# A change to a kernel

A Trainium2 kernel in raw Bass. Each change is traced through the code before it is run; then its result is given, and at the end why.

## The inputs

From the reference program:

~~~python
kernel_name = 'mk_flamingo_gated_d4_seqx_r8_8a6472'
~~~

The reference program's inputs, by name, type and shape:

~~~text
x: float32 [4, 512, 128]
ctx_1024: float32 [4, 77, 128]
mask_BxSxS2_bk0: bool [4, 512, 77]
mask_Bx1x1xS2_bf1: bool [4, 1, 1, 77]
g_xattn: float32 [4]
g_ffn: float32 [4]
L0_xattn_Wq: float32 [128, 128]
L0_xattn_bq: float32 [128]
L0_xattn_Wk: float32 [128, 128]
L0_xattn_bk: float32 [128]
L0_xattn_Wv: float32 [128, 128]
L0_xattn_bv: float32 [128]
L0_xattn_Wo: float32 [128, 128]
L0_xattn_bo: float32 [128]
L0_ffn_router_w: float32 [128, 8]
L0_ffn_router_b: float32 [8]
L0_ffn_expert_w: float32 [8, 128, 128]
L0_ffn_expert_b: float32 [8, 128]
L1_xattn_Wq: float32 [128, 128]
L1_xattn_Wk: float32 [128, 128]
L1_xattn_Wv: float32 [128, 128]
L1_xattn_gq: float32 [128]
L1_xattn_bq: float32 [128]
L1_xattn_gk: float32 [128]
L1_xattn_bk: float32 [128]
L1_xattn_gv: float32 [128]
L1_xattn_bv: float32 [128]
L1_ffn_gate_w: float32 [8, 128]
L1_ffn_wg: float32 [8, 512, 128]
L1_ffn_bg: float32 [8, 512]
L1_ffn_wi: float32 [8, 512, 128]
L1_ffn_bi: float32 [8, 512]
L1_ffn_wo: float32 [8, 128, 512]
L1_ffn_bo: float32 [8, 128]
L2_xattn_Wq: float32 [128, 1024]
L2_xattn_bq: float32 [1024]
L2_xattn_Wk: float32 [128, 1024]
L2_xattn_bk: float32 [1024]
L2_xattn_Wv: float32 [128, 1024]
L2_xattn_bv: float32 [1024]
L2_xattn_Wo: float32 [1024, 128]
L2_xattn_bo: float32 [128]
L2_ffn_g1: float32 [128]
L2_ffn_Wq: float32 [128, 128]
L2_ffn_Wdkv: float32 [128, 64]
L2_ffn_Wuk: float32 [64, 128]
L2_ffn_Wuv: float32 [64, 128]
L2_ffn_Wo: float32 [128, 128]
L2_ffn_g2: float32 [128]
L2_ffn_gate_w: float32 [128, 8]
L2_ffn_w1: float32 [8, 128, 256]
L2_ffn_w2: float32 [8, 256, 128]
L3_xattn_w_q: float32 [128, 128]
L3_xattn_b_q: float32 [128]
L3_xattn_w_k: float32 [128, 128]
L3_xattn_b_k: float32 [128]
L3_xattn_w_v: float32 [128, 128]
L3_xattn_b_v: float32 [128]
L3_xattn_w_o: float32 [128, 128]
L3_xattn_b_o: float32 [128]
L3_ffn_Wp1: float32 [128, 128]
L3_ffn_bp1: float32 [128]
L3_ffn_Wp2: float32 [128, 8]
L3_ffn_bp2: float32 [8]
L3_ffn_W1: float32 [8, 128, 256]
L3_ffn_b1: float32 [8, 256]
L3_ffn_W2: float32 [8, 256, 128]
L3_ffn_b2: float32 [8, 128]
L3_ffn_Wo: float32 [128, 128]
L3_ffn_bo: float32 [128]
~~~

## The kernel

This version passes the check below. Parts that the changes do not touch are left out, as marked.

~~~python
import numpy as np
import concourse.bass as bass
from concourse import mybir
from contextlib import ExitStack
F32 = mybir.dt.float32
BF16 = mybir.dt.bfloat16
F16 = mybir.dt.float16
I32 = mybir.dt.int32
U8 = mybir.dt.uint8
ALU = mybir.AluOpType
ACT = mybir.ActivationFunctionType
AX = mybir.AxisListType
B, S, D = 4, 512, 128
KEYS = 77
H, HD = 16, 8
HD2 = 64
P = 128
TB = S // P
NT = B * TB
HK = H * KEYS
RG = 4
GK = H // RG * KEYS
CK = B * KEYS
NC = -(-HK // P)
LAST = HK - (NC - 1) * P
# ... lines 26 to 49 left out
X0, F0, X1, F1, X2, MLA, MOE, X3, F3 = range(9)
KV1 = 2
ROUNDS = {X0: 1, F0: 1, X1: 2, F1: 1, X2: 1, MLA: 2, MOE: 1, X3: 1, F3: 1}
TURNED = {X0: 1, F0: 1, X1: 2, F1: 1, X2: 1, MLA: 1, MOE: 1, X3: 1, F3: 1}
def before(table, s, kv):
    return sum(B * table[i] for i in range(s)) + (kv if s > X1 else 0)
ROUND0 = {s: before(ROUNDS, s, KV1) + (KV1 if s == X1 else 0) for s in range(9)}
TURN0 = {s: before(TURNED, s, KV1) + (KV1 if s == X1 else 0) + (B - 1 if s == X0 else 0) for s in range(9)}
X_NEW = {X0: NT, F0: NT, X1: NT, F1: 2 * B, X2: NT, MLA: B, MOE: NT * E, X3: B + NT, F3: B}
XNEW0 = {s: 2 + sum(X_NEW[i] for i in range(s)) for s in range(10)}
LAYER = {X0: 0, X1: 1, X2: 2, X3: 3}
KV_PS0 = {X0: 0, X1: 2, X2: 3, X3: 3 + H}
KV_SB0 = {X0: 0, X3: 2}
FOLD = {X0: 0, X1: 1, X3: 2}
WARM = {MLA: 18, MOE: 10, F3: 10}
FOLDS = 3 * H
# ... lines 66 to 79 left out
VROW = H * 2 * VE
VCOLS = TB * VROW + 2 * (16 - VE)
def extra(k):
    for name, every, offset, first, count in (("keys", 16, -20, 1, B), ("queries", 16, -18, 1, B), ("values", 16, -6, 0, B),
                                              ("turn", 4, -3, 0, QUADS), ("out", 8, 15, 0, UNITS),
                                              ("mix", 16, 24, 0, B), ("write", 16, 27, 0, B)):
        n, rest = divmod(k - offset, every)
        if rest == 0 and first <= n < count:
            return name, n
    return None
def side_turn(h):
    return 2 * (h - 2) if h < 4 else 4 * (h - 3)
def side_query(h):
    return side_turn(h) + (1 if h < 4 else 2)
def side_piece(p):
    return 5 + 2 * p if p < 2 * (HALVES - 4) else 4 + 2 * (HALVES - 4) + p
STEPS = range(-LEAD, 16 * B + 12)
# ... lines 97 to 102 stand in the diff
        self.n = k if g is None else g * u + k
        self.group = k // TB if g is None else (g + k // TB if u == TB else None)
    def slot(self, m):
        return self.k % m
def skewed_loop(eng, steps, total, unroll):
    deep = max(lag for _, lag in steps)
    turns = (total - deep) // unroll
    t = 0
    while t < total + deep:
        if t == deep and turns > 1:
            with eng.Fori(0, turns) as g:
                for i in range(unroll):
                    for f, lag in steps:
                        f(Tile(g, unroll, t + i - lag))
            t += turns * unroll
        else:
# ... lines 119 to 129 left out
GROUPS = {
    "a": [("ident", P), ("hm", H), ("hg", H // RG), ("desc", E), ("gates", 8), ("ctxT", CK),
# ... lines 132 to 135 left out
    "c": [("2wqT", 8 * D), ("2wk", 8 * D), ("2wv", 8 * D), ("2wo", 8 * D), ("2b", 24), ("2bo", D), ("2cm", KEYS)],
# ... lines 137 to 150 left out
def build(nc, x_in, packed, w_ffn1, w_moe, w_mla, split2, w_ffn3, rope, mask1, mask3, normed1, sums1, out):
    ctx = ExitStack()
    with ctx:
# ... lines 154 to 158 left out
        def w(name, rows=P):
            a, n = PLACE[name]
            return W[0:rows, a:a + n]
# ... lines 162 to 167 left out
        KBD = sb("KBD", [P, B, HK])
        KBG = KBD[:, :, :].rearrange("p b n -> p (b n)")[:, 0:B * GK].rearrange("p (b n) -> p b n", b=B)
        VW = sb("VW", [P, B, NC, D])
        VBD = sb("VBD", [P, HK])
        att = sb("att", [P, 4, HK])
        PT = sb("PT", [P, 2, NC, P])
        C = sb("C", [P, B * HK])
        U = sb("U", [P, E * EXPERT])
        mask_u8 = sb("mask_u8", [P, NT * KEYS], U8)
        mask3_u8 = sb("mask3_u8", [P, CK], U8)
        identb = sb("identb", [P, P], BF16)
        cmaskb = sb("cmaskb", [P, HK], BF16)
# ... lines 180 to 188 left out
        mx = sb("mx", [P, 2, H])
        rs = sb("rs", [P, 2, H])
        ri = sb("ri", [P, 2, H])
        rec = sb("rec", [P, TB, RG, 2])
# ... lines 193 to 197 left out
        att_flat = att[:, :, :].rearrange("p a n -> p (a n)")
        wT_s = att_flat[:, 2 * HK:2 * HK + P]
        bias_rows = [C[:, 3 * HK:3 * HK + S], C[:, 4096 + SLOTS * E:4096 + SLOTS * E + S]]
        weighted = C[:, 2048:2048 + NT * D].rearrange("p (t d) -> p t d", d=D)
        wT_c = PT[0:E, 0, 0:TB, :]
        G = att[:, :, :].rearrange("p a n -> p (a n)")[:, 0:12 * NT * E].rearrange("p (k t e) -> p k t e", k=12, e=E)
        xn_at = (xn_s, PT[:, 1, 4:8, :])
        VBD_at = (VBD[:, :], att[:, 3, :])
        VBD0_at = VBD_at + (C[:, HK:2 * HK], C[:, 2 * HK:3 * HK])
        mask3_f = att[:, 1, 0:CK]
        KBD_rows = KBD[:, :, :].rearrange("p b n -> p (b n)")
        kT_s = att[:, 0, 0:CK]
        vT_s = PT[:, 0, 0:4, :].rearrange("p c n -> p (c n)")[:, 0:CK]
        kA_s = att[:, 0, 2 * CK:3 * CK]
        kB_s = att[:, 0, 3 * CK:4 * CK]
        kT2_at = PLACE["0wq"][0]
        kT2 = [W[:, kT2_at + c * CK:kT2_at + (c + 1) * CK] for c in range(H // 2 - 1)] + [mask_u8[:, :].bitcast(F32)]
        vT2 = [KBD_rows[:, NT * ROW + c * CK:NT * ROW + (c + 1) * CK] for c in range(H // 2)]
        VWT = U[:, 4096:4096 + B * HK].rearrange("p (b n) -> p b n", b=B)
# ... lines 217 to 227 left out
        lanes = C[:, 0:K2 * NT * P // 2].bitcast(BF16).rearrange("p (n l) -> p n l", l=P)
        entries = VW_flat[:, 0:K2 * NT * 3 * SLOTS // 2].bitcast(BF16).rearrange("p (n q j) -> p n q j", n=K2 * NT, q=3)
        back = (FT[:, :].rearrange("p (t d) -> p t d", d=D),
                U[:, 9100:9100 + NT * D].rearrange("p (t d) -> p t d", d=D))
        sg1 = FT[:, 0:2 * HID1].rearrange("p (a n) -> p a n", a=2)
        hh1 = FT[:, 2 * HID1:4 * HID1].rearrange("p (a n) -> p a n", a=2)
        chosen1 = att[:, :, :].rearrange("p a n -> p (a n)")[:, 12 * NT * E:12 * NT * E + 2 * EXPERT]\
            .rearrange("p (a n) -> p a n", a=2)
        fits = VBD[:, 0:E * NT].rearrange("p (e t) -> p e t", e=E)
        ranks = VBD[:, E * NT:2 * E * NT].rearrange("p (e t) -> p e t", e=E)
        rk = VBD[:, 2 * E * NT:2 * E * NT + 5 * K2 * NT].rearrange("p (k n) -> p k n", k=5)
        rkb = VBD[:, 840:840 + 3 * K2 * NT // 2].bitcast(BF16).rearrange("p (k n) -> p k n", k=3)
        laneb = VBD[:, 900:900 + P // 2].bitcast(BF16)
        tileb = VBD[:, 964:964 + (SLOTS + 1) // 2].bitcast(BF16)
        weight = VBD[:, 984:984 + RING]
        counts = VBD[:, 512:512 + 4 * E].rearrange("p (k e) -> p k e", k=4)
        plan = VBD[:, 544:544 + 3 * SLOTS].rearrange("p (q j) -> p q j", q=3)
        src_row, dst_row, owner = (VBD[:, 704 + k * SLOTS:704 + (k + 1) * SLOTS].bitcast(I32) for k in range(3))
# ... lines 246 to 252 stand in the diff
        o_s = C[:, B * S:2 * B * S].rearrange("p (t d) -> p t d", d=D)
        oT_s = C[:, 2 * B * S:2 * B * S + S]
        unused = (C[:, 2 * B * S + S:2 * B * S + S + S // 2].bitcast(BF16), U[:, 8192 + S:8192 + S + S // 2].bitcast(BF16))
        oT = U[:, 8192:8192 + S]
        stack_at = (W[:, PLACE["2wqT"][0]:PLACE["2wqT"][0] + HOLD * 2 * S], U[:, 4096:4096 + HOLD * 2 * S])
        keys, queries = (a.bitcast(BF16).rearrange("p (r g n) -> p r g n", r=HOLD, g=WAYS) for a in stack_at)
        w_q = U[:, 11264:11264 + P]
        w_uk = U[0:LAT, 11264 + P:11264 + 2 * P]
        chosen_row = U[:, 11264 + 2 * P:11264 + 2 * P + WAYS]
        spare_at = PLACE["0we"][0]
        k_rest, q_rest = W[:, spare_at:spare_at + S], W[:, spare_at + S:spare_at + 2 * S]
        k_pieces, q_pieces = (a.bitcast(BF16).rearrange("p (i n) -> p i n", i=PIECES)
                              for a in (W[:, spare_at + 2 * S:spare_at + 2 * S + PIECES * S // 2], VBD[:, 0:PIECES * S // 2]))
        negT = VBD[:, 768:768 + S // 2].bitcast(BF16)
        nm = VBD[:, 1024:1024 + 2 * WAYS * TB].rearrange("p (a g i) -> p a g i", a=2, g=WAYS)
        nm_pieces = VBD[:, 1056:1056 + TB * 32].bitcast(BF16).rearrange("p (a i r) -> p a i r", a=2, i=TB)
# ... lines 269 to 275 left out
        sel = att[:, 0:2, 0:SEL]
        hh3 = att_flat[:, 2 * HK:2 * HK + 2 * J2 * S].rearrange("p (a f n) -> p a f n", a=2, f=J2)
        bo3 = att_flat[:, 2 * HK + 2 * J2 * S + 6 * B * E:2 * HK + 2 * J2 * S + 6 * B * E + D]
        G3 = att_flat[:, 2 * HK + 2 * J2 * S:2 * HK + 2 * J2 * S + 6 * B * E].rearrange("p (k b e) -> p k b e", k=6, e=E)
        wide = PT[:, :, 0:E, :]
        hsum = PT[:, :, E, :]
        ps = ctx.enter_context(nc.psum_tensor("ps", [P, 8, BANK], F32))
        flat = ps[:, :, :].rearrange("p b n -> p (b n)")
# ... lines 284 to 297 left out
        y_set, nb_set, tables_set, scratch = sem("y_set"), sem("nb_set"), sem("tables_set"), sem("scratch")
# ... lines 299 to 302 left out
        staged, scores, scores_read, rowmax, shifted = map(sem, ("q_staged", "scores", "scores_read", "rowmax", "shifted"))
# ... lines 304 to 330 left out
        CREDITS = [(turned, B), (turned_sb, B), (q_ps, B - 1), (q_sb, B - 1), (vw_ps, 4), (vw_sb, 3), (up_ps, 2), (silu, 2), (down_ps, 4),
                   (x_new, 2), (scores, 2), (scores_read, 1), (shifted, 1), (expd, 2), (probs, 2), (probsT_ps, 6),
                   (probsT, 3), (attn_out, 2)]
        def tiles_before(s):
            return LAYER[s] * NT
# ... lines 336 to 343 left out
        def tok(b, i, n=1):
            return bass.ds(b * TB + i, n)
        def cols(b, n=S):
            return bass.ds(b * n, n)
        def batch(t, b):
            v = t[:, bass.ds(b, 1)]
            return v.rearrange("p b n -> p (b n)") if len(v.shape) == 3 else v.rearrange("p b c n -> p (b c n)")
        def heads(a):
            return a.rearrange("p (h k) -> p h k", k=KEYS)
        def by_group(a):
            return a.rearrange("p (g h k) -> p g h k", g=RG, k=KEYS)
        def group_scores(s):
            if s == X2:
                return heads(flat[:, 0:HK])
            return ps[:, 0:RG, 0:GK].rearrange("p g (h k) -> p g h k", k=KEYS)
        def over_group_keys(a):
            return a.rearrange("p (g h) -> p g h", g=RG).unsqueeze(3).to_broadcast([P, RG, H // RG, KEYS])
        def over_keys(a):
            return a.unsqueeze(2).to_broadcast([P, H, KEYS])
        def fold_of(u):
            if u < H:
                return u, 2
            pair, rest = divmod(u - H, 4)
# ... lines 367 to 369 left out
        def folded(u):
            h, k = fold_of(u)
            return (KBD[:, :, :], C[:, :].rearrange("p (b n) -> p b n", b=B), VWT)[k][:, :, h * KEYS:(h + 1) * KEYS]
        def attended(s, t):
            return ps[:, 6 + t.slot(2), 0:D] if s == X2 else ps[:, 7, t.slot(2) * D:(t.slot(2) + 1) * D]
# ... lines 375 to 385 left out
        def _(sp):
# ... lines 387 to 395 left out
            for g in "bcde":
                a, z = WIDTH[g]
                load(W[:, a:z], packed[:, a:z], g)
                if g == "b":
                    load(mask_u8[:, :].rearrange("p (t k) -> p t k", k=KEYS),
                         mask1.bitcast(U8).rearrange("(t p k) -> p t k", p=P, k=KEYS), "b")
# ... lines 402 to 407 left out
            for b in range(B):
                for a in range(K2):
                    rows = bass.ds(a * NT * P + b * S, S)
# ... lines 411 to 449 left out
        def _(pe):
            mm = pe.matmul
            ident = w("ident")
# ... lines 453 to 457 left out
            def turn(nth, rounds, rows=P, s=None, b=0):
# ... lines 459 to 462 left out
                for i in range(TB):
                    src = xn1[:, b * TB + i, 0:D] if s in (F0, F1) else xn_at[nth % 2][0:rows, i, :]
                    t = pe.transpose(ps[:, bank, i * rows:(i + 1) * rows], src, ident[0:rows, 0:rows])
# ... lines 466 to 472 left out
                    keep_warm(WARM[s])
                for b in range(B + ahead):
                    if b < B:
                        if b == 0 and ahead:
                            pe.wait_ge(turned_sb, TURN0[s] + 1)
                        turn(TURN0[s] + b, ROUND0[s] + first + b + 1, s=s, b=b)
                    if after is not None and b >= ahead:
                        after(b - ahead)
            def turned_copied(s, b):
                pe.wait_ge(turned_sb, TURN0[s] + b + 2)
            def route(s, b, weight):
                turned_copied(s, b)
                for i in range(TB):
                    t = mm(ps[:, 6, (b * TB + i) * E:(b * TB + i + 1) * E],
                           FT[:, (b * TB + i) * P:(b * TB + i + 1) * P], weight, start=True, stop=True)
                t.then_inc(router_ps, 1)
# ... lines 489 to 495 stand in the diff
                    mm(ps[:, 2 + b, :], wT_s[rows, :], bias_rows[n][rows, :], start=True, stop=True).then_inc(wb_ps, 1)
            def fold_values(s, wo, b):
                n = FOLD[s] * B + b
                pe.wait_ge(vbd, n + 1)
                pe.wait_ge(vw_sb, n + (3 if s == X0 else 1))
                for c in range(NC):
                    m = P if c < NC - 1 else LAST
                    to = ps[0:m, fold_bank(s, b) + c // 4, (c % 4) * D:(c % 4 + 1) * D]
                    t = mm(to, VBD_at[b % 2][:, c * P:c * P + m], wo, start=True, stop=s != X0 or c > 0)
                    if s == X0 and c == 0:
                        t = mm(to, ident, w("0bo"), start=False, stop=True)
                t.then_inc(vw_ps, 1)
            def keys_values(s):
                if s != X2:
                    starts(pe, s)
                if s in (X0, X3):
                    l = LAYER[s]
# ... lines 513 to 516 left out
                    if s == X3:
                        mm(ps[:, 2, 0:CK], w("rot"), kT_s, start=True, stop=True).then_inc(kv_ps, 1)
                        pe.wait_ge(kv_chain, 3)
                    if s == X3:
                        fold_values(s, w("3wo"), 0)
                elif s == X1:
                    for b in range(B):
                        t = mm(ps[0:KEYS, b // 2, (b % 2) * 2 * D:(b % 2 + 1) * 2 * D],
                               w("ctxT")[:, b * KEYS:(b + 1) * KEYS], w("1wkv"), start=True, stop=True)
                    t.then_inc(kv_ps, 1)
                    for r in range(KV1):
                        turn(TURN0[X1] - KV1 + r, ROUND0[X1] - KV1 + r + 1, rows=KEYS)
                    fold_values(s, ident, 0)
                else:
                    pe.wait_ge(out_sb, SLOTS)
                    pe.wait_ge(wo_set, SLOTS)
                    for u in range(FOLDS):
# ... lines 534 to 538 left out
                        lhs = (w("2wqT")[rows, c * D:(c + 1) * D],
                               w("2b")[rows, c:c + 1].to_broadcast([HD2, P]),
                               w("2wo")[rows, c * D:(c + 1) * D])[k]
                        mm(ps[:, u % 6, 0:CK], lhs, (kT2, kT2, vT2)[k][c][rows, :], start=True, stop=True).then_inc(fold_ps, 1)
                    pe.wait_ge(fold_act, FOLDS - BY_DVE)
                    pe.wait_ge(fold_dve, BY_DVE)
                    for b in range(B):
                        if b >= 2:
                            pe.wait_ge(fold_act, FOLDS - BY_DVE + b - 1)
                        for c in range(NC):
                            m = P if c < NC - 1 else LAST
                            k = 3 * (b % 2) + c // 4
                            t = pe.transpose(ps[0:m, k, (c % 4) * D:(c % 4 + 1) * D], VWT[:, b, c * P:c * P + m],
                                             ident)
                        t.then_inc(fold_ps, 1)
            def cross(s):
# ... lines 555 to 562 stand in the diff
                    if s == X2:
                        for c in range(3):
                            a, z = c * BANK, min((c + 1) * BANK, HK)
                            m = mm(flat[:, a:z], qs[:, t.slot(2), :], batch(KBD, t.group)[:, a:z],
                                   start=True, stop=not causal)
# ... lines 568 to 577 stand in the diff
                                       start=False, stop=True)
                    m.then_inc(scores, 1)
                def turn_probs(t):
                    pe.wait_ge(probs, t.n + n0 + 3)
                    if isinstance(t.n, int) and t.n == 0 and s != X2:
                        pe.wait_ge(vw_sb, (FOLD[s] + 1) * B + 1)
                    for k in range(3):
                        pe.wait_ge(probsT, t.n * 3 + 3 * n0 + k + 1)
                        if s == X0 and k == 1 and 1 <= t.n <= 2 * PARTS:
                            pe.wait_ge(side_sb, side_piece(t.n - 1) + 1)
                        for c in range(4 * k, min(4 * k + 4, NC)):
                            m = P if c < NC - 1 else LAST
                            q = pe.transpose(ps[0:m, (3 if s == X2 else 4) + k, (c % 4) * P:(c % 4 + 1) * P],
                                             att[:, 2 + t.slot(2), c * P:c * P + m], ident)
                        q.then_inc(probsT_ps, 1)
                    if isinstance(t.n, int) and t.n == 0 and s == X3:
                        pe.wait_ge(vw_bo, 2)
                def late_fold(t):
                    if s != X2 and isinstance(t.n, int) and t.n + 2 < B:
                        fold_values(s, ident if s == X1 else w(f"{LAYER[s]}wo"), t.n + 2)
                def product(t):
                    if s == X0 and t.n in (0, 2 * TB, 3 * TB):
                        pe.wait_ge(side_sb, side_piece(PARTS * (t.n // TB - 1) - 1) + 1 if t.n else side_query(3) + 1)
                    pe.wait_ge(x_new, t.n + XNEW0[s] + (B if s == X3 else 0) - (1 if s == X2 else 0))
                    for k in range(3):
                        pe.wait_ge(probsT, t.n * 3 + 3 * n0 + k + 4)
                        for c in range(4 * k, min(4 * k + 4, NC)):
                            m = P if c < NC - 1 else LAST
                            q = mm(attended(s, t), PT[0:m, t.slot(2), c, :],
                                   batch(VW, t.group)[0:m, c * D:(c + 1) * D], start=(c == 0), stop=(c == NC - 1))
                    q.then_inc(attn_out, 1)
                if s != X2:
                    pe.wait_ge(kbd, FOLD[s] + 1)
                if s == X2:
                    pe.wait_ge(vw_bo, 1)
                elif s != X0:
# ... lines 614 to 619 stand in the diff
                    return score, product, turn_probs
                skewed_loop(pe, [(score, 0), (late_fold, 0), (product, 3), (turn_probs, 2)], NT, TB if s == X2 else NT)
            def experts():
                units = E * J2
                per = E * TB
                x0 = XNEW0[MOE]
                pe.wait_ge(x_new, x0)
                def chunk(c):
                    def up(u):
                        e, j = divmod(u, J2)
                        pe.wait_ge(silu, c * units + UNIT0 + u - 1)
                        mm(ps[:, u % 2, :], W1M[:, e, j * P:(j + 1) * P], FT[:, cols(c)], start=True, stop=True)\
                            .then_inc(up_ps, 1)
                    def down(u):
                        e, j = divmod(u, J2)
                        pe.wait_ge(silu, c * units + UNIT0 + u + 1)
# ... lines 636 to 657 left out
            def dispatch():
                project2(range(H // 2))
# ... lines 660 to 662 left out
                mm(ps[:, 7, E:2 * E], w("one").to_broadcast([P, P]), totals, start=True, stop=True).then_inc(rank_ps, 1)
                project2(range(H // 2, H))
                pe.wait_ge(ctx_sb, H)
# ... lines 666 to 675 left out
            def routed():
                def turn_rows(j):
# ... lines 678 to 682 left out
                    pe.transpose(ps[:, j % 2, 0:P], picked[:, j % RING, 0:D], ident).then_inc(got_ps, 1)
# ... lines 684 to 716 left out
            def turn_half(h):
                pe.wait_ge(s_xn, 2 * h + 2)
                pe.wait_ge(side_sb, side_turn(h))
                for i in range(2):
                    t = pe.transpose(half_of(h)[:, i * P:(i + 1) * P], xn_s[:, 2 * (h % 2) + i, :], ident)
# ... lines 722 to 725 left out
            def fold_piece(p):
                b = 2 + p // PARTS
                pe.wait_ge(vbd, b + 1)
                for i in range(2):
# ... lines 730 to 733 left out
                    if c == 0:
                        t = mm(to, ident, w("0bo"), start=False, stop=True)
                t.then_inc(side_ps, 1)
            def first_cross():
                score, product, turn_probs = cross(X0)
# ... lines 739 to 788 left out
            fold_values(X1, ident, 1)
            for b in range(B):
                turn(TURN0[X1] + B + b, ROUND0[X1] + B + b + 1)
            cross(X1)
# ... lines 793 to 797 left out
            cross(X2)
# ... lines 799 to 812 left out
            def beside(name, n):
# ... lines 814 to 832 left out
                elif name == "out":
                    pe.wait_ge(oT_sb, n + 1)
                    for i in range(TB):
                        t = pe.transpose(bank[:, block_of(i)], oT[:, block_of(i)], ident)
                elif name == "mix":
                    for i in range(TB):
                        t = pe.transpose(bank[:, block_of(i)], o_s[:, n * TB + i, :], ident)
# ... lines 840 to 899 left out
            keys_values(X3)
# ... lines 901 to 905 left out
            def q3(b):
                turned_copied(X3, b)
# ... lines 908 to 911 left out
            prepare(X3, q3)
            rotate(B - 1)
            fold_values(X3, w("3wo"), 1)
            cross(X3)
# ... lines 916 to 919 left out
            for b in range(B):
                t = mm(ps[:, 7, b * E:(b + 1) * E], hp_s[:, b:b + 1].to_broadcast([P, P]), w("wp2"),
# ... lines 922 to 924 left out
            def up3(t):
                pe.wait_ge(sel_done, t.n + 1)
                for f in range(J2):
                    mm(ps[:, 4 * t.slot(2) + f, :], sel[:, t.slot(2), f * P:(f + 1) * P], FT[:, cols(t.n)],
                       start=True, stop=True).then_inc(h3_ps, 1)
            def down3(t):
                for f in range(J2):
                    pe.wait_ge(h3_sb, t.n * J2 + f + 1)
                    a = HID2 + J2 + f * D
                    m = mm(ps[:, 2, :], sel[:, t.slot(2), a:a + D], hh3[:, t.slot(2), f, :],
# ... lines 935 to 943 left out
        def _(act):
# ... lines 945 to 967 left out
            def keys_values(s):
                if s != X2:
                    starts(act, s)
                if s in (X0, X3):
                    b_ = w(f"{LAYER[s]}b")
# ... lines 973 to 977 left out
                    if s == X3:
# ... lines 979 to 987 left out
                else:
                    for u in range(FOLDS):
                        if u % 3 != 2:
                            act.wait_ge(fold_ps, u + 1)
                            go(folded(u), ps[:, u % 6, 0:CK].rearrange("p (b k) -> p b k", k=KEYS), ACT.Copy)\
# ... lines 993 to 996 left out
            def cross(s, scale):
                n0 = tiles_before(s)
                k0 = 3 if s == X2 else 4
                def stage(t):
                    act.wait_ge(scores, t.n + n0 + 1)
                    q = FT[:, bass.ds(t.n * P, P)]
                    if s == X1:
                        go(qs[:, t.slot(2), :], q, ACT.Copy, scale=HD ** -0.5).then_inc(staged, 1)
                    else:
                        go(qs[:, t.slot(2), :], q, ACT.Copy).then_inc(staged, 1)
                def exponent(t):
                    act.wait_ge(shifted, t.n + n0 + 2)
                    act.wait_ge(probsT_ps, t.n * 3 + 3 * n0 + 3)
                    go(att[:, 2 + t.slot(2), :], att[:, t.slot(2), :], ACT.Exp, scale=scale).then_inc(expd, 1)
                def evacuate(t):
                    act.wait_ge(attn_out, t.n + n0 + 1)
                    for k in range(3):
                        act.wait_ge(probsT_ps, t.n * 3 + 3 * n0 + k + 7)
                        if k < 2:
                            go(PT[:, t.slot(2), 4 * k:4 * k + 4, :].rearrange("p c n -> p (c n)"), ps[:, k0 + k, :],
                               ACT.Copy).then_inc(probsT, 1)
                        else:
                            go(PT[:, t.slot(2), 8, :], ps[:, k0 + 2, 0:P], ACT.Copy)
                            go(PT[0:LAST, t.slot(2), 9, :], ps[0:LAST, k0 + 2, P:2 * P], ACT.Copy).then_inc(probsT, 1)
                def late_fold(t):
                    if s != X2 and isinstance(t.n, int) and t.n + 2 < B:
                        fold_values(s, t.n + 2)
                if s == X0:
                    return stage, evacuate, exponent
                skewed_loop(act, [(stage, 0), (evacuate, 3), (exponent, 1), (late_fold, 0)], NT, TB)
# ... lines 1027 to 1094 left out
            def first_cross():
                stage, evacuate, exponent = cross(X0, HD ** -0.5)
# ... lines 1097 to 1152 left out
            cross(X1, 1.0)
# ... lines 1154 to 1165 left out
            take_projected(range(TB, H))
# ... lines 1167 to 1177 left out
            cross(X2, HD2 ** -0.5)
# ... lines 1179 to 1250 left out
            keys_values(X3)
            for b in range(B):
                turned_copy(X3, b, 0, [(xnT_s[:, :], None, None)])
                act.wait_ge(q_ps, b + 2 * B + 1)
                go(FT[:, cols(b)], ps[:, 6, :], ACT.Identity, bias=w("3b")[:, 0:1]).then_inc(q_sb, 1)
            fold_values(X3, 1)
            act.wait_ge(roped, B)
            cross(X3, HD ** -0.5)
# ... lines 1259 to 1263 left out
            def gelu3(t):
                sl = t.slot(2)
# ... lines 1266 to 1270 left out
            def result3(t):
                act.wait_ge(r3_ps, t.n + 1)
                wait(act, o3_ps, t.n)
                go(r_s[:, :, :].rearrange("p i d -> p (i d)"), ps[:, 2, :], ACT.Identity,
                   bias=sel[:, t.slot(2), SEL - 1:SEL]).then_inc(r3_sb, 1)
            skewed_loop(act, [(gelu3, 0), (result3, 1)], B, 2)
        @block.gpsimd
        def _(pool):
# ... lines 1279 to 1288 left out
            def block_values(s, b):
                pool.wait_ge(vw_ps, b + FOLD[s] * B + 1)
                tt(heads(VBD_at[b % 2]), vT_s[:, b * KEYS:(b + 1) * KEYS].unsqueeze(1).to_broadcast([P, H, KEYS]),
# ... lines 1292 to 1304 left out
            def cross(s):
                n0 = tiles_before(s)
                def normalize(t):
                    pool.wait_ge(recip, t.n + n0 + 1)
                    p = heads(att[:, 2 + t.slot(2), :])
                    tt(p, p, over_keys(ri[:, t.slot(2), :]), ALU.mult).then_inc(probs, 1)
                skewed_loop(pool, [(normalize, 0)], NT, TB)
            pool.wait_ge(ld["a"], 16)
            root(ROUND0[X0], 0)
            pool.wait_ge(s_xn, TB)
            pool.wait_ge(kv_sb, KV_SB0[X0] + 2)
            for b in range(B):
                tt(heads(VBD0_at[b]), vT_s[:, b * KEYS:(b + 1) * KEYS].unsqueeze(1).to_broadcast([P, H, KEYS]),
                   over_keys(w("hm")), ALU.mult).then_inc(vbd, 1)
                if b == 0:
                    root(ROUND0[X0] + 1, 1)
# ... lines 1321 to 1327 stand in the diff
            cross(X0)
            roots(F0)
            def sum0(t):
                pool.wait_ge(e0_scaled, t + 1)
                a = wide[:, t % 2, 0:HALF // 2, :]
                tt(a, a, wide[:, t % 2, HALF // 2:HALF, :], ALU.add).then_inc(e0_pair, 1)
                pool.wait_ge(e0_pair, t + 1)
                if t >= 2:
                    pool.wait_ge(x_new, XNEW0[F0] + t - 1)
                tt(hsum[:, t % 2, :], wide[:, t % 2, 0, :], wide[:, t % 2, 1, :], ALU.add).then_inc(e0_half, 1)
            for t in range(NT):
                sum0(t)
            values_and_roots(X1)
            roots(X1, 1)
            cross(X1)
            roots(F1)
            pool.wait_ge(plan_chain, PLANS)
            pool.wait_ge(xn_out, 16)
            def pick(j):
# ... lines 1347 to 1349 left out
                pool.indirect_dma_start(picked[:, j % RING, :], None, normed1,
                                        bass.IndirectOffsetOnAxis(src_row[:, j:j + 1], 0)).then_inc(got[j % RING], 16)
            def send(j):
                pool.wait_ge(out_sb, j + 1)
                pool.indirect_dma_start(sums1, bass.IndirectOffsetOnAxis(dst_row[:, j:j + 1], 0),
# ... lines 1355 to 1371 left out
            cross(X2)
# ... lines 1373 to 1377 left out
            def fill(r):
                pool.memset(queries[:, r, :, :], 0.0).then_inc(rows_zero, 1)
                pool.tensor_copy(keys[:, r, :, :], chosen_row.unsqueeze(2).to_broadcast([P, WAYS, S]))\
# ... lines 1381 to 1428 left out
            def spread(n):
# ... lines 1430 to 1432 left out
                pool.tensor_copy(queries[rows, n % HOLD, :, :],
                                 negT[rows, :].unsqueeze(1).to_broadcast([PIECES * WAYS, WAYS, S])).then_inc(neg_set, 1)
# ... lines 1435 to 1455 left out
            for b in range(B):
                t = pool.tensor_scalar(heads(nb3[:, b, :]),
                                       mask3_u8[:, b * KEYS:(b + 1) * KEYS].unsqueeze(1).to_broadcast([P, H, KEYS]),
                                       -NEG, NEG, ALU.mult, ALU.add)
            t.then_inc(nb_set, 1)
            values_and_roots(X3)
            cross(X3)
            roots(F3)
        @block.vector
        def _(dve):
# ... lines 1466 to 1516 left out
            def block_keys(s):
                starts(dve, s)
                dst = KBG.rearrange("p b (h k) -> p b h k", k=KEYS)
                if s == X1:
                    dve.wait_ge(turned_sb, TURN0[X1])
                elif s == X0:
                    dve.wait_ge(kv_sb, 1)
                for b in range(B):
                    t = tt(dst[:, b], kT_s[:, b * KEYS:(b + 1) * KEYS].unsqueeze(1).to_broadcast([P, H // RG, KEYS]),
                           w("hg").unsqueeze(2).to_broadcast([P, H // RG, KEYS]), ALU.mult)
                t.then_inc(kbd, 1)
            def add_output_bias(s):
                if s == X2:
                    dve.wait_ge(fold_act, FOLDS - BY_DVE + B)
                else:
                    dve.wait_ge(vw_sb, (FOLD[s] + 1) * B + 1)
                tt(VW[:, :, 0, :], VW[:, :, 0, :], w(f"{LAYER[s]}bo").unsqueeze(1).to_broadcast([P, B, D]), ALU.add)\
                    .then_inc(vw_bo, 1)
            def cross(s):
                n0 = tiles_before(s)
# ... lines 1537 to 1565 stand in the diff
                           ALU.subtract).then_inc(shifted, 1)
                def total(t):
                    dve.wait_ge(expd, t.n + n0 + 3)
                    v.tensor_reduce(rs[:, t.slot(2), :], heads(att[:, 2 + t.slot(2), :]), AX.X, ALU.add)\
                        .then_inc(rowsum, 1)
                def invert(t):
                    dve.wait_ge(rowsum, t.n + n0 + 1)
                    dve.wait_ge(probs, t.n + n0 + 1)
                    v.reciprocal(ri[:, t.slot(2), :], rs[:, t.slot(2), :]).then_inc(recip, 1)
                def early_moments(t):
                    if isinstance(t.n, int) and 0 <= t.n - (NT - TB) < EARLY:
                        b = t.n - (NT - TB)
                        dve.wait_ge(x_new, XNEW0[s] + (B if s == X3 else 0) + (b + 1) * TB)
                        moments(ROUND0[s + 1] + b, rows_of(x, b), b)
                        if s in (X0, X1) and b == EARLY - 1:
                            for n in range(AHEAD):
                                normed_rows(s + 1, n)
                def update(t):
                    dve.wait_ge(attn_out, t.n + n0 + 3)
                    xt = x[:, bass.ds(t.n, 1), :].rearrange("p t d -> p (t d)")
                    stt(xt, attended(s, t), tg[:, LAYER[s]:LAYER[s] + 1], xt, ALU.mult, ALU.add)\
                        .then_inc(x_new, 1)
# ... lines 1588 to 1594 stand in the diff
                skewed_loop(dve, steps + [(late_bias, 0), (update, 3), (early_moments, 3)], NT, TB)
            def gate(s, n, base, tanh):
                c = Chain(dve, gate_chain, base)
                g = lambda k: G[:, k, :, :]
                one = lambda k: G[:, 3, :, k:k + 1]
                wide_ = lambda a: a.to_broadcast([P, NT, E])
                desc = w("desc").unsqueeze(1).to_broadcast([P, NT, E])
                lg = ps[:, 6, 0:NT * E].rearrange("p (i e) -> p i e", e=E)
                dve.wait_ge(router_ps, (n + 1) * B)
                def first_largest(src, k, m, m2):
                    c.link(v.tensor_reduce(one(m), src, AX.X, ALU.max))
                    c.link(tt(g(k), src, wide_(one(m)), ALU.subtract))
                    c.link(stt(g(k + 1), g(k), 0.0, desc, ALU.is_ge, ALU.mult))
                    c.link(v.tensor_reduce(one(m2), g(k + 1), AX.X, ALU.max))
                    c.link(tt(g(k + 1), g(k + 1), wide_(one(m2)), ALU.is_equal))
                    return g(k + 1)
                if s == F0:
                    c.link(tt(g(0), lg, w("0rb").unsqueeze(1).to_broadcast([P, NT, E]), ALU.add))
# ... lines 1613 to 1622 left out
                    assert c.k == TOP1, c.k
# ... lines 1624 to 1644 left out
                assert c.k == (TOP2 if s == F1 else TOP2N), c.k
# ... lines 1646 to 1665 left out
            def dispatch():
# ... lines 1667 to 1680 left out
                c.link(tt(fits[:, :, :], ps[:, 7, E:2 * E].unsqueeze(2).to_broadcast([P, E, NT]),
                          w("step").unsqueeze(1).to_broadcast([P, E, NT]), ALU.is_gt))
                c.link(v.tensor_reduce(counts[:, 0, :], fits[:, :, :], AX.X, ALU.add))
                c.link(v.tensor_tensor_scan(counts[:, 1, :], w("one").to_broadcast([P, E]), counts[:, 0, :], 0.0,
# ... lines 1685 to 1687 left out
                c.link(stt(fits[:, :, :], ranks[:, :, :], -1.0, counts[:, 3, :].unsqueeze(2).to_broadcast([P, E, NT]),
                           ALU.add, ALU.add))
                slot = G[:, 0:2, :, :]
                c.link(tt(slot, both, fits[:, :, :].rearrange("p e t -> p t e").unsqueeze(1).to_broadcast([P, K2, NT, E]),
                          ALU.mult))
                r = lambda k: rk[:, k, :]
                c.link(v.tensor_reduce(r(0), slot.rearrange("p k t e -> p (k t) e"), AX.X, ALU.add))
# ... lines 1695 to 1699 left out
                wide_n = lambda a: a.unsqueeze(2).to_broadcast([P, K2 * NT, SLOTS])
                c.link(tt(entries[:, :, 0, :], wide_n(rkb[:, 1, :]), tileb[:, 0:SLOTS].unsqueeze(1)
                          .to_broadcast([P, K2 * NT, SLOTS]), ALU.is_equal))
                ts(entries[:, :, 1, :], entries[:, :, 0, :], w("row"), None, ALU.mult)
                tt(entries[:, :, 2, :], entries[:, :, 0, :], wide_n(rkb[:, 2, :]), ALU.mult).then_inc(entered, 1)
                for k in range(K2):
                    at = slice(k * NT, (k + 1) * NT)
                    tt(lanes[:, at, :], rkb[:, 0, at].unsqueeze(2).to_broadcast([P, NT, P]),
                       laneb.unsqueeze(1).to_broadcast([P, NT, P]), ALU.is_equal).then_inc(lanes_set, 1)
                fit = lambda a: a.unsqueeze(1).to_broadcast([P, SLOTS, E])
                owned_by = C[:, 4096:4096 + SLOTS * E].rearrange("p (j e) -> p j e", e=E)
                c.link(tt(owned_by, w("tile").unsqueeze(2).to_broadcast([P, SLOTS, E]), fit(counts[:, 1, :]), ALU.is_ge))
                c.link(v.tensor_reduce(plan[:, 0, :], owned_by, AX.X, ALU.add))
                c.link(ts(owner[:, :], plan[:, 0, :], float(E - 1), 0.0, ALU.min, ALU.max))
                assert c.k == RANKS, c.k
# ... lines 1715 to 1724 left out
                assert c.k == PLANS, c.k
            def routed():
                held = {}
                def expert(j):
# ... lines 1729 to 1734 left out
                    return W1E[:, bass.ds(held[j], 1), :].rearrange("p e n -> p (e n)")
# ... lines 1736 to 1779 left out
            v.tensor_copy(identb[:, :], w("ident")).then_inc(bf_done, 1)
# ... lines 1781 to 1790 left out
            cross(X0)
# ... lines 1792 to 1818 left out
                    dve.wait_ge(x_new, XNEW0[F0] + t)
                    add_weighted_bias(b, ps[:, 2 + b, :].rearrange("p (i d) -> p i d", d=D), wb_added)
                    dve.wait_ge(wb_added, b + 1)
            starts(dve, X1)
            dve.wait_ge(kv_ps, KV_PS0[X1] + 1)
            kv = [lambda i, r=r: ps[0:KEYS, i // 2, (2 * (i % 2) + r) * D:(2 * (i % 2) + r + 1) * D] for r in range(KV1)]
            n0, t0 = ROUND0[X1], TURN0[X1]
            for r in range(KV1):
                moments(n0 - KV1 + r, kv[r], r, rows=KEYS)
            for r in range(KV1):
                normed(n0 - KV1 + r, t0 - KV1 + r, kv[r], xn_of(t0 - KV1 + r, KEYS), r, rows=KEYS)
            dve.wait_ge(s_xn, TB * n0)
            norm_x(X1)
            block_keys(X1)
            for b in range(B):
                dve.wait_ge(q_ps, b + B + 1)
# ... lines 1835 to 1842 stand in the diff
            dispatch()
            routed()
            dve.wait_ge(ld["c"], 16)
            for u in range(2, FOLDS, 3):
                dve.wait_ge(fold_ps, u + 1)
                v.tensor_copy(folded(u), ps[:, u % 6, 0:CK].rearrange("p (b k) -> p b k", k=KEYS)).then_inc(fold_dve, 1)
            for b in range(B):
                dve.wait_ge(x_new, XNEW0[F1] + B + b + 1)
                moments(ROUND0[X2] + b, rows_of(x, b), b)
            starts(dve, X2)
            dve.wait_ge(ld["d"], 16)
            v.tensor_copy(heads(cmaskb[:, :]), w("2cm").unsqueeze(1).to_broadcast([P, H, KEYS])).then_inc(bf_done, 1)
            for b in range(B):
                normed(ROUND0[X2] + b, TURN0[X2] + b, rows_of(x, b), xn_of(TURN0[X2] + b), b)
            add_output_bias(X2)
            dve.wait_ge(fold_dve, BY_DVE)
            cross(X2)
# ... lines 1860 to 1885 left out
            def beside(name, n):
                if name == "out":
# ... lines 1888 to 1894 left out
                    tt(half.rearrange("p i (g m d) -> p i g m d", g=WAYS, m=2), o[:, :, :, :, 0:HD],
                       rec[:, :, :, :].unsqueeze(4).to_broadcast([P, TB, WAYS, 2, HD]), ALU.mult).then_inc(extra_read, 1)
# ... lines 1897 to 1915 left out
            starts(dve, X3)
            dve.wait_ge(ld["e"], 32)
            dve.wait_ge(ld["rope"], 16)
            dve.wait_ge(kv_ps, KV_PS0[X3] + 3)
            c = Chain(dve, kv_chain)
            perb = lambda a: a.rearrange("p (b k) -> p b k", k=KEYS)
            table = lambda a: a[:, 0:KEYS].unsqueeze(1).to_broadcast([P, B, KEYS])
# ... lines 1923 to 1930 left out
            dve.wait_ge(x_new, XNEW0[X3] + B)
            norm_x(X3)
            block_keys(X3)
# ... lines 1934 to 1940 left out
            cross(X3)
# ... lines 1942 to 1945 left out
            for b in range(B):
# ... lines 1947 to 1950 left out
                tt(y[:, b * TB:(b + 1) * TB, :], xn_at[nth % 2][:, :, :],
                   bo3[:, :].unsqueeze(1).to_broadcast([P, TB, D]), ALU.add).then_inc(y_set, 1)
# ... lines 1953 to 1956 left out
            of = lambda a: a.unsqueeze(1).to_broadcast([P, B, E])
# ... lines 1958 to 1960 left out
            c.link(tt(G3[:, 1, :, :], G3[:, 0, :, :], one(0).to_broadcast([P, B, E]), ALU.subtract))
# ... lines 1962 to 1969 left out
            def select(t):
                wait(dve, r3_ps, t.n - 1)
                wait(dve, r3_sb, t.n - 1)
                v.tensor_copy(sel[:, t.slot(2), :], W3F[:, bass.ds(expert[t.n], 1), :].rearrange("p e n -> p (e n)"))\
# ... lines 1974 to 1990 left out
def _pack(i):
    f = np.float32
    ident = np.eye(P, dtype=f)
# ... lines 1994 to 1997 left out
    causal = np.where(np.arange(KEYS)[None, :] > np.arange(P)[:, None], f(-1e30), f(0)).astype(f)
    diag = np.where(np.arange(P)[None, :] > np.arange(P)[:, None], f(-1e30), f(0)).astype(f)
    two = lambda a: a.reshape(8, P, D).transpose(1, 0, 2).reshape(P, 8 * D)
    v = {
        "ident": ident,
        "hg": (np.arange(P)[:, None] // HD % (H // RG) == np.arange(H // RG)[None, :]).astype(f),
        "hm": (np.arange(P)[:, None] // HD == np.arange(H)[None, :]).astype(f),
# ... lines 2005 to 2009 left out
        "0bo": _rows(i["L0_xattn_bo"], KEYS),
# ... lines 2011 to 2026 left out
        "2bo": _rows(i["L2_xattn_bo"], KEYS), "2cm": causal,
# ... lines 2028 to 2032 left out
        "3bo": _rows(i["L3_xattn_b_o"], KEYS), "rot": rot,
# ... lines 2034 to 2037 left out
    for n in order:
        assert v[n].shape == (P, PLACE[n][1]), (n, v[n].shape)
# ... lines 2040 to 2050 left out
def _rope():
# ... lines 2052 to 2054 left out
    theta = np.tile(np.repeat(theta, 2, axis=1), (1, H)).T
# ... lines 2056 to 2095 left out
~~~

## The check

Each version is built for the chip and then run in the instruction-level simulator with its race detector on. The run must end, and the outputs must be finite and agree with the reference within bounds. A version can fail by a data race, a semaphore race, a deadlock, NaN or inf, wrong values, a read of memory that it has not written, or a refusal by the build. The simulator fills memory that was never written with NaN and refuses most reads of bytes that still belong to an earlier tile.

## Change 1, to the kernel above

~~~diff
--- before.py
+++ after.py
@@ -97,6 +97,8 @@
 EXTRAS = [extra(k) for k in STEPS if extra(k) is not None]
 NTH = {e: n for n, e in enumerate(EXTRAS)}
 READS = {e: sum(a != "write" for a, _ in EXTRAS[:n + 1]) for n, e in enumerate(EXTRAS)}
+BAR = ((4.0 * 1024, 238.0 * 1024), (27.0 * 512, 127.0))
+assert sum(a * b for a, b in BAR) == 1.0e9
 class Tile:
     def __init__(self, g, u, k):
         self.k = k
@@ -246,7 +248,9 @@
         W1M = U[:, 0:E * HID2].rearrange("p (e n) -> p e n", e=E)
         W2M = U[:, E * HID2:2 * E * HID2].rearrange("p (e j d) -> p e j d", e=E, d=D)
         W3F = U[:, 4096:4096 + E * SEL].rearrange("p (e n) -> p e n", e=E)
-        mneg = C[:, 0:NT * KEYS].rearrange("p (t k) -> p t k", k=KEYS)
+        barred = [C[:, a * NT * KEYS // 2:(a + 1) * NT * KEYS // 2].bitcast(BF16).rearrange("p (t k) -> p t k", k=KEYS)
+                  for a in range(2)]
+        bar_by = [C[:, 4210 + a * P // 2:4210 + (a + 1) * P // 2].bitcast(BF16) for a in range(2)]
         rope_a, rope_b = PT[:, 0, 4:8, :].rearrange("p c n -> p (c n)"), PT[:, 1, 0:4, :].rearrange("p c n -> p (c n)")
         nb3 = C[:, 0:B * HK // 2].bitcast(BF16).rearrange("p (b n) -> p b n", b=B)
         c_s = C[:, 0:B * S]
@@ -489,7 +493,7 @@
             def weighted_bias(n):
                 pe.wait_ge(w_ready, n + 1)
                 pe.transpose(ps[:, 2, 0:P], w_all[:, :, :].rearrange("p t e -> p (t e)"), ident).then_inc(wT_ps, 1)
-                pe.wait_ge(tables_set, 3)
+                pe.wait_ge(tables_set, 4)
                 pe.wait_ge(wT_sb, n + 1)
                 for b in range(B):
                     rows = slice(TB * E * b, TB * E * (b + 1))
@@ -555,8 +559,8 @@
                 n0 = tiles_before(s)
                 def score(t):
                     pe.wait_ge(staged, t.n + n0 + 1)
-                    if s in (X1, X2):
-                        pe.wait_ge(scores_read, t.n + (LAYER[s] - 1) * NT + 1)
+                    if s == X2:
+                        pe.wait_ge(scores_read, t.n + 1)
                     else:
                         pe.wait_ge(shifted, t.n + n0 + 1)
                     causal = s == X2 and t.k % TB == 0
@@ -568,10 +572,15 @@
                             if causal:
                                 m = mm(flat[:, a:z], identb[:, :], cmaskb[:, a:z], start=False, stop=True)
                     else:
+                        if s == X1:
+                            for a in range(2):
+                                for g in range(RG):
+                                    mm(ps[:, g, 0:GK], bar_by[a], barred[a][:, t.n:t.n + 1, :].to_broadcast([P, H // RG, KEYS]),
+                                       start=a == 0, stop=False)
                         for g in range(RG):
                             rows = slice(32 * g, 32 * g + 32)
                             m = mm(ps[:, g, 0:GK], qs[rows, t.slot(2), :], batch(KBG, t.group)[rows, :],
-                                   start=True, stop=s != X3)
+                                   start=s != X1, stop=s != X3)
                         if s == X3:
                             for g in range(RG):
                                 m = mm(ps[:, g, 0:GK], identb[:, :], batch(nb3, t.group)[:, g * GK:(g + 1) * GK],
@@ -614,6 +623,8 @@
                     pe.wait_ge(vw_sb, FOLD[s] * B + 3)
                 if s == X2:
                     pe.wait_ge(bf_done, 2)
+                if s == X1:
+                    pe.wait_ge(tables_set, 4)
                 if s == X3:
                     pe.wait_ge(nb_set, 1)
                 if s == X0:
@@ -1321,7 +1332,10 @@
                     root(ROUND0[X0] + 2, 2)
                     root(ROUND0[X0] + 3, 3)
             pool.wait_ge(ld["b"], 32)
-            pool.tensor_scalar(C[:, 0:NT * KEYS], mask_u8[:, :], 1.0e9, -1.0e9, ALU.mult, ALU.add).then_inc(tables_set, 1)
+            for a in range(2):
+                pool.tensor_scalar(bar_by[a], w("ident"), BAR[a][0], None, ALU.mult)
+                pool.tensor_scalar(C[:, a * NT * KEYS // 2:(a + 1) * NT * KEYS // 2].bitcast(BF16), mask_u8[:, :], BAR[a][1],
+                                   -BAR[a][1], ALU.mult, ALU.add).then_inc(tables_set, 1)
             for n, name in enumerate(("0eb", "1bo")):
                 tt(bias_rows[n].rearrange("p (i d) -> p i d", d=D), w(name).unsqueeze(1).to_broadcast([P, TB, D]),
                    w("hg").unsqueeze(2).to_broadcast([P, TB, D]), ALU.mult).then_inc(tables_set, 1)
@@ -1537,29 +1551,24 @@
                 def add_to_scores(t):
                     dve.wait_ge(scores, t.n + n0 + 3)
                     dve.wait_ge(expd, t.n + n0 + 1)
-                    if s == X1:
-                        m = mneg[:, bass.ds(t.n, 1), :].to_broadcast([P, H, KEYS])
-                        m = m.rearrange("p (g h) k -> p g h k", g=RG)
-                        tt(by_group(att[:, t.slot(2), :]), group_scores(s), m, ALU.add).then_inc(scores_read, 1)
-                    else:
-                        tt(att[:, t.slot(2), :], flat[:, 0:HK], batch(C[:, :].rearrange("p (b n) -> p b n", b=B), t.group),
-                           ALU.add).then_inc(scores_read, 1)
+                    tt(att[:, t.slot(2), :], flat[:, 0:HK], batch(C[:, :].rearrange("p (b n) -> p b n", b=B), t.group),
+                       ALU.add).then_inc(scores_read, 1)
                 def largest(t):
-                    if s in (X1, X2):
+                    if s == X2:
                         src = heads(att[:, t.slot(2), :])
-                        dve.wait_ge(scores_read, t.n + (LAYER[s] - 1) * NT + 2)
+                        dve.wait_ge(scores_read, t.n + 2)
                     else:
                         src = group_scores(s)
                         dve.wait_ge(scores, t.n + n0 + 3)
                         dve.wait_ge(expd, t.n + n0 + 1)
                     top = mx[:, t.slot(2), :]
-                    if s not in (X1, X2):
+                    if s != X2:
                         top = top.rearrange("p (g h) -> p g h", g=RG)
                     v.tensor_reduce(top, src, AX.X, ALU.max).then_inc(rowmax, 1)
                 def shift(t):
                     a = heads(att[:, t.slot(2), :])
                     dve.wait_ge(rowmax, t.n + n0 + 1)
-                    if s in (X1, X2):
+                    if s == X2:
                         tt(a, a, over_keys(mx[:, t.slot(2), :]), ALU.subtract).then_inc(shifted, 1)
                     else:
                         tt(by_group(att[:, t.slot(2), :]), group_scores(s), over_group_keys(mx[:, t.slot(2), :]),
@@ -1588,7 +1597,7 @@
                 def late_bias(t):
                     if s == X3 and isinstance(t.n, int) and t.n == 1:
                         add_output_bias(s)
-                if s in (X1, X2):
+                if s == X2:
                     steps = [(add_to_scores, 0), (total, 1), (largest, 0), (invert, 1), (shift, 0)]
                 else:
                     steps = [(largest, 0), (shift, 0), (total, 1), (invert, 1)]
@@ -1835,8 +1844,6 @@
                 moments(n0 + B + b, lambda i: ps[:, 3 + b, i * D:(i + 1) * D], b)
             for b in range(B):
                 normed(n0 + B + b, t0 + B + b, lambda i: ps[:, 3 + b, i * D:(i + 1) * D], xn_of(t0 + B + b), b)
-            dve.wait_ge(tables_set, 1)
-            cross(X1)
             starts(dve, F1)
             norm_x(F1, EARLY)
             gate(F1, 1, TOP1, tg[:, 5:6])
~~~

### Trace

1. Hunks in order.
- Line 97: constants `BAR` and an assert on their sum.
- Line 246: `mneg` (fp32, `C[:, 0:NT * KEYS]`) is replaced by `barred`, two BF16 views of the same words, and `bar_by`, two BF16 views of `C` from column 4210.
- Line 489: `weighted_bias` on PE waits for `tables_set` 4 instead of 3.
- Line 555: the PE `score` for X1 waits on `shifted` instead of `scores_read`; X2's `scores_read` target loses its layer offset.
- Line 568: for X1, eight BF16 matmuls go into banks 0 to 3 ahead of the query-key matmuls, which now have `start=s != X1`.
- Line 614: PE waits for `tables_set` 4 before X1.
- Line 1321: Pool writes `bar_by` and `barred`, with two increments of `tables_set`.
- Lines 1537 and 1588: the DVE `cross` serves X1 by the path of X0 and X3, reading scores straight from PSUM.
- Line 1835: in the main DVE stream `dve.wait_ge(tables_set, 1)` and `cross(X1)` go; `starts(dve, F1)` stays.

2. Constants. 4.0\*1024 = 4096 and 238\*1024 = 243712, with product 998244352. 27\*512 = 13824 times 127 is 1755648. The sum is 1000000000, so the assert holds. 238, 27 and 127 each fit an 8-bit significand, so all four numbers are exact in BF16. A mask byte of 1 gives x - x = 0, and a byte of 0 gives -243712 or -127. The values close.

3. Space in `C`. HK = 16\*77 = 1232, so `C` has 4\*1232 = 4928 columns. NT\*KEYS = 1232, and `barred` takes columns 0 to 616 and 616 to 1232, the bytes `mneg` had. `bar_by` takes 4210 to 4274 and 4274 to 4338. `bias_rows[0]` is 3696 to 4208, which ends before 4210. `bias_rows[1]` starts at 4096 + SLOTS\*E. The definitions of SLOTS and E are left out, so a disjointness proof with it is not available here. `owned_by` in DVE `dispatch` starts at column 4096 and may cover `bar_by`, but it belongs to the MOE stage, after X1's scores.

4. Pool's writes. Each trip of `for a in range(2)` issues the identity scaling and then the mask scaling; the second carries `.then_inc(tables_set, 1)`. Does the increment also cover `bar_by[a]`? The Trainium skill's GPSIMD page says that a core starts instruction N+1 as it finishes its share of N, and that completion needs all eight cores. The second instruction's completion therefore implies that each core has finished its part of the first. The operands are SBUF only, which Pool may use. The count is two here plus two in the `"0eb", "1bo"` loop, 4 in all, matching both PE waits.

5. New matmuls. For X1, `skewed_loop(pe, ..., NT, TB if s == X2 else NT)` has unroll 16, so turns = (16 - 3)//16 = 0 and the loop is fully unrolled; `t.n` is an integer. `barred[a][:, t.n:t.n+1, :]` is [128, 1, 77], broadcast to [128, 4, 77], 308 columns, within one 512-column bank. For each of banks 0 to 3, a = 0 has `start=True`, a = 1 has `start=False`, and then the query-key product has `start=False, stop=True`. With an identity stationary operand, the sum is the mask plus the score. This closes.

6. Who serves X1 on DVE? The definition of `cross(s)` is rewritten so that X1 takes `steps = [(largest, 0), (shift, 0), (total, 1), (invert, 1)]`. The call is another matter. The last hunk has

`-            dve.wait_ge(tables_set, 1)`
`-            cross(X1)`

with no plus line, and its header is `-1835,8 +1844,6`, two lines fewer. Could the call have moved elsewhere? The preceding hunk runs `-1588,7 +1597,7`, an offset of +9, and the last one starts at the same +9, so nothing was inserted between. Nothing follows it either. The other DVE calls are `cross(X0)`, `cross(X2)` and `cross(X3)`. DVE therefore runs `normed(...)` for X1 and goes straight to `starts(dve, F1)`.

7. The other engines still call it. PE has `cross(X1)` after its turns, ACT has `cross(X1, 1.0)`, and Pool has `cross(X1)` before `roots(F1)`. Who can raise `shifted` for them? The printed producer is the DVE `shift` step; `CREDITS` gives it 1. After X0's 16 tiles its value is 17.

8. PE by hand, n0 = `tiles_before(X1)` = 16.
- t = 0: `pe.wait_ge(shifted, t.n + n0 + 1)` asks for 17, which is met. The matmuls run and `scores` rises to 2 + 16 + 1 = 19.
- t = 1: the wait asks for 18. Only DVE's `shift` for X1 tile 0 could give 18. It is never issued before X2, so PE stops here.
- A middle tile 8 would ask for 25 and tile 15 for 32, neither reached.

9. ACT by hand. `stage(0)` asks for `scores` 17, which the earlier 18 already meets. At step 1 of the skewed loop `stage(1)` asks for 18, and `exponent` for tile 0 asks `shifted` for 0 + 16 + 2 = 18. That is the same missing increment, so ACT stops. Pool's `normalize(0)` asks `recip` for 17. `recip` has no credit in `CREDITS`, and `invert` gave 16 in X0, so Pool stops as well.

10. Can DVE release them later? Its next steps are `starts(dve, F1)` and `norm_x(F1, EARLY)`, whose bodies are left out, then `gate(F1, 1, TOP1, ...)`. The gate contains `dve.wait_ge(router_ps, (n + 1) * B)` = 8. The second group of `router_ps` increments comes from PE's F1 `route`, after PE's `cross(X1)`. PE is held at score 1 of X1, so DVE cannot pass the gate. The next `shift` that DVE would issue lies in `cross(X2)`, beyond that gate. The four engines wait on one another for good.

11. Could another fault come earlier? If DVE were let through `starts` it would also need Pool's roots for F1, and `roots(F1)` stands behind Pool's blocked `cross(X1)`. The DVE code that could touch `C` columns 4096 onward, from `dispatch` on, is beyond the gate. The scores in banks 0 to 3 are not overwritten, since PE is stopped. No printed line gives a race before the stall.

12. `scores_read` for X2. X1 no longer increments it. The credit is 1, PE asks for t.n + 1 and `largest` for t.n + 2, so tile 0 meets 1 and then 2. Those counts agree with each other, but X2 is never reached.

13. Weighing: the mask arithmetic, the `tables_set` count and the accumulation flags hold. The fault met first, and on any schedule, is the missing DVE `cross(X1)`: `shifted` stays at 17 while PE and ACT need 18, and DVE is held at `router_ps` 8 behind PE. The forecast is a deadlock.

Verdict before the run: it deadlocks (chance of passing: 2 in 100).

### Result

The version deadlocked.

~~~text
DeadlockException: Deadlock detected!
simulate(): machine quiescent with 50 timeline(s) still parked — deadlock:
  core 0 I-10981: parked on SemWait { wait: SyncWait { sync_type: semaphore, id: 119, ant_name: Some("x_new"), wait_mode: sem_ge_imm, wait_value: Some(50), wait_reg: None }, receive_overhead_ns: 7 }
  core 0 I-1389: parked on SemWait { wait: SyncWait { sync_type: semaphore, id: 157, ant_name: Some("shifted"), wait_mode: sem_ge_imm, wait_value: Some(18), wait_reg: None }, receive_overhead_ns: 29 }
[cut]
~~~

## Trying a fix

Steps 6 to 9 found it: `cross(X1)` is gone from the DVE stream, so I-1389 waits for `shifted` 18 after 17. The parked `x_new` 50 equals `XNEW0[X1]` 34 plus 16 missing updates. The message is cut. A repair restores the call before `starts(dve, F1)`.

~~~diff
--- before.py
+++ after.py
@@ -1845,4 +1845,5 @@
             for b in range(B):
                 normed(n0 + B + b, t0 + B + b, lambda i: ps[:, 3 + b, i * D:(i + 1) * D], xn_of(t0 + B + b), b)
+            cross(X1)
             starts(dve, F1)
             norm_x(F1, EARLY)
~~~

The call supplies sixteen increments each of `shifted`, `recip` and `x_new`. The deleted `tables_set` wait can stay out, since PE now reads the mask and waits for 4. The X1 path matches X0 and X3, and X2's `scores_read` counts agree. The remaining risk is a left-out writer of `C` columns 4210 to 4337, or an unseen `tables_set` count, either hidden by the stall. Passing is likely. Chance of passing: 85 in 100.

The patched version passed the check.

The pass confirms that restoring `cross(X1)` ends the deadlock, and it raised no fault in the left-out code that the forecast feared, though the patched version was not run on a chip. The patch cures the fault: it supplies the missing increments and gives up nothing of the change. The matmul and mask hunks passed only together; none was tested alone.

## Why change 1 failed

The rule comes from the code: a wait whose increments are never issued cannot pass. Before the change, DVE's own `cross(X1)` ran beside those of PE, ACT and Pool and gave each wait its increment. The Trainium skill's page on debugging hangs lists unsatisfiable semaphore waits as a cause of hangs, so a chip would hang too (not run).

The trace in hindsight. Steps 6 to 9 decided it, and their counts hold; the trace did not count `x_new`. Step 5 is loose in one phrase: `bar_by[a]` is the identity times `BAR[a][0]`, as step 4 has it, and the sum is the mask plus the score only with that scale. Steps 10 and 13 rested on left-out bodies: "DVE is held at `router_ps` 8 behind PE" likely names a later wait. The parked wait on `x_new` suggests that DVE likely stopped earlier, before the gate, in `starts(dve, F1)` or `norm_x(F1, EARLY)`. The missing call is still the cause, but in that case step 10's "The four engines wait on one another for good" does not hold for DVE. In the printed code only DVE's own `update` raises `x_new` for X1, so DVE would wait for increments that its own stream leaves out, not for PE. Step 3 names the wrong stage for `owned_by`: DVE calls `dispatch` right after `gate(F1, 1, TOP1, tg[:, 5:6])`, so it belongs to F1, not to MOE. That it comes after X1's scores still holds. The patched version, which differs only by the call, settles the doubts on the mask matmuls, the `tables_set` count and X2's `scores_read` for the simulator.

To carry over. When a change rewrites a stage that several engines run in step, check that each engine's stream still calls it, and count the semaphores that the removed call alone raised against the waits left in the others.
